# A change to a kernel

A Trainium2 kernel in raw Bass. Each change is traced through the code before it is run; then its result is given, and at the end why.

## The inputs

The reference program's inputs, by name, type and shape:

~~~text
L0_attn_x: float32 [16, 1024, 256]
L0_attn_Wq: float32 [128, 128]
L0_attn_Wk: float32 [128, 128]
L0_attn_Wv: float32 [128, 128]
L0_attn_Wo: float32 [256, 128]
L0_attn_bo: float32 [256]
L0_ffn_cn_w1: float32 [256, 256]
L0_ffn_cn_b1: float32 [256]
L0_ffn_cn_w2: float32 [256, 128]
L0_ffn_cn_b2: float32 [128]
L0_ffn_cn_w3: float32 [128, 64]
L0_ffn_cn_b3: float32 [64]
L0_ffn_cn_w4: float32 [64, 1]
L0_ffn_cn_b4: float32 [1]
L0_ffn_gc_w1: float32 [256, 128]
L0_ffn_gc_b1: float32 [128]
L0_ffn_gc_w2: float32 [128, 64]
L0_ffn_gc_b2: float32 [64]
L0_ffn_gc_w3: float32 [64, 1]
L0_ffn_gc_b3: float32 [1]
L0_ffn_adaptive_range: float32 [1]
~~~

## The kernel

This version passes the check below. Parts that the changes do not touch are left out, as marked.

~~~python
import itertools
from contextlib import ExitStack
import concourse.bass as bass
from concourse import mybir
F32 = mybir.dt.float32
BF16 = mybir.dt.bfloat16
ACT = mybir.ActivationFunctionType
ALU = mybir.AluOpType
AX = mybir.AxisListType
P = 128
BANK = 512
EPS = 1e-5
# ... lines 13 to 16 left out
NT = 8
NH = 2
TPH = 4
NG = 4
STEPS = 64
GROUPS = NH * NG
UNITS = 256
PER_GROUP = 32
ROWS = DH * len(TERMS)
MROWS = 3
SUM_PARTS = 2
SUM_ROWS = H * SUM_PARTS
# ... lines 29 to 45 left out
LEAD = 112
LEAD0 = 60
RELOAD = 12
LAY_COUPLING = (8, 11)
GIVE_X = 4
FACTORS, WHOLE, CROSS, KEEP = 2, tuple(range(5, 13)), (13, 14, 15, 16), 18
STORE, LOAD = 32, 40
STATS0, ROOT0, NORM0, TURN_X = (0, 1, 2, 3), 4, (5, 5, 5, 6), (7, 8)
PROJECT_QK, SPLIT, PROJECT_V = (17, 19, 21, 22), (20, 21, 23, 24), (26, 28)
INVERT, DIVIDE, WO, STATS1, ROOT1 = 1, (3, 3), (5, 5, 6, 6), (6, 6, 8, 9), 9
NORM1, ADD1, STATS2, ROOT2 = (11, 11, 12, 12), (13, 14, 15, 17), (16, 19, 19, 20), 19
NORM2, STATE = (22, 22, 23, 26), (26, 27, 28, 29)
# ... lines 58 to 68 stand in the diff
    HP = H // 2
    SCALE = 1.0 / float(E // H) ** 0.5
    MU = 2 * 2 * TPH
    assert (S, E, D // H) == (1024, 256, DH)
    x_dram = a["x"].rearrange("n (p t) e -> n p t e", p=P)
    out_dram = a["out"].rearrange("n (p t) e -> n p t e", p=P)
    with ExitStack() as ctx:
        def sb(name, shape, dt=F32):
            return ctx.enter_context(nc.sbuf_tensor(name, shape, dt))
        def sem(name):
            return ctx.enter_context(nc.semaphore(name))
        scoresT_ps = ctx.enter_context(nc.psum_tensor("scoresT_ps", [P, 4 * BANK], F32))
        ring_ps = ctx.enter_context(nc.psum_tensor("ring_ps", [P, RING * BANK], F32))
        heads_ps = ctx.enter_context(nc.psum_tensor("heads_ps", [P, BANK], F32))
        x_in = sb("x_in", [P, NT, E])
        x_sb = sb("x_sb", [P, NT, E])
        q_rows = sb("q_rows", [P, 2, HP, S], BF16)
        k_rows = sb("k_rows", [P, 2, HP, S], BF16)
        v_sb = sb("v_sb", [P, 2, NT, H, DH + 2])
        p_sb = sb("p_sb", [P, 2, 4, BANK])
        couple = sb("couple", [P, 4, BANK])
        headsT = sb("headsT", [P, NH, NG, BANK])
# ... lines 91 to 95 left out
        y_sb = sb("y_sb", [P, NT, E])
# ... lines 97 to 117 left out
        warm = sb("warm", [P, 1])
        max_parts = sb("max_parts", [P, 2, 2, MU])
        max_all = sb("max_all", [P, MU])
        max_rest = sb("max_rest", [P, MU])
        max_wide = sb("max_wide", [P, P], BF16)
        max_split = max_wide[:, 0:MROWS * MU].rearrange("p (s j q) -> p s j q", s=2 * 2, j=MROWS)
        max_rows = sb("max_rows", [P, 1, P], BF16)
        stats = [sb(f"stats{i}", [P, NT, (6, 6, 12)[i]]) for i in range(3)]
        moments = [sb(f"moments{i}", [P, NT, 2]) for i in range(3)]
        rstd = [sb(f"rstd{i}", [P, NT]) for i in range(3)]
        offset = [sb(f"offset{i}", [P, NT]) for i in range(3)]
        kappa = sb("kappa", [P, 2, 3, NT])
# ... lines 130 to 136 stand in the diff
        sums = sb("sums", [P, 2, NH])
        mean_g = sb("mean_g", [P, 2])
        hg1, hg2, tg = sb("hg1", [P, 1]), sb("hg2", [D // 2, 1]), sb("tg", [P, 1])
        first_weights, weights_loaded, x_in_loaded = sem("first_weights"), sem("weights_loaded"), sem("x_in_loaded")
        first_loaded = [sem(f"first_loaded{i}") for i in range(4)]
        x_loaded, mid_stored, out_stored = sem("x_loaded"), sem("mid_stored"), sem("out_stored")
        x_back, kappa_laid = sem("x_back"), [sem(f"kappa_laid{c}") for c in range(2)]
        rows_laid = [[sem(f"rows_laid{i}{g}") for g in range(NG)] for i in range(2)]
        pool_laid = [sem(f"pool_laid{g}") for g in range(NG)]
        max_turned, max_rows_laid = sem("max_turned"), sem("max_rows_laid")
        heads_laid, tail_laid, sums_given = sem("heads_laid"), sem("tail_laid"), sem("sums_given")
        sums_laid = [sem(f"sums_laid{h}") for h in range(NH)]
        scores_done, pv_done = sem("scores_done"), sem("pv_done")
        max_done = [sem(f"max_done{i}") for i in range(2)]
        ffn_done = [sem(f"ffn_done{k}") for k in range(2)]
        xT_done, qk_done, v_done = sem("xT_done"), sem("qk_done"), sem("v_done")
        wo_done = sem("wo_done")
        yT_done, g_done = sem("yT_done"), sem("g_done")
        exp_done, heads_evac = sem("exp_done"), sem("heads_evac")
        featx_ready, qk_evac, v_ready = sem("featx_ready"), sem("qk_evac"), sem("v_ready")
        state_ready = sem("state_ready")
        y_taken, mid_done = sem("y_taken"), sem("mid_done")
        g_act = sem("g_act")
        hid_done, coupled = [[sem(f"{name}{k}") for k in range(2)] for name in ("hid_done", "coupled")]
        norm_act = [sem(f"norm_act{i}") for i in range(3)]
        ones_laid = sem("ones_laid")
        const_dve, max_taken, max_joined = sem("const_dve"), sem("max_taken"), sem("max_joined")
        inverted, divided = sem("inverted"), sem("divided")
        mean_done = sem("mean_done")
        twist_b_done, state_b_done = [[sem(f"{name}{k}") for k in range(2)] for name in ("twist_b_done", "state_b_done")]
        stats_done = [sem(f"stats_done{i}") for i in range(3)]
        moments_done = [sem(f"moments_done{i}") for i in range(3)]
        const_pool, pool_step, max_cut = sem("const_pool"), sem("pool_step"), sem("max_cut")
        rest_done, low_done, added1 = sem("rest_done"), sem("low_done"), sem("added1")
# ... lines 171 to 176 stand in the diff
            "p (i j n) -> p i j n", i=2, j=4)]
        couples = [couple, k_rows[:, N % 2, 0:4, :].rearrange("p s n -> p (s n)").bitcast(F32).rearrange(
            "p (j n) -> p j n", j=4)]
        ones_rows = lambda side: k_rows[64 * side + 32:64 * side + 64, :, :, :].rearrange(
            "p s h n -> p (s h n)").bitcast(F32)
        def valid(b):
            return 0 <= b < N
        def units_until(count):
            return max(0, min(N * UNITS + LAY_AFTER + 1, count))
        def units_in_step(b, n, third):
            if b < 0:
# ... lines 188 to 211 left out
        def track(b):
            return (1, 0) if b == N - 1 else (0, b)
        def layer_bank(b, l, second=0):
            i = FIRST_BANK[l] + second
            return banks[RING - 1 + i] if b == N - 1 else scoresT_ps[:, i * BANK:(i + 1) * BANK]
# ... lines 217 to 223 left out
        def by_token(tile):
            return tile.rearrange("p (q t) -> p t q", t=TPH)
        def other_of(b):
            return state[:, b % 2, :, :].rearrange("p f (t e) -> p (f t) e", t=TPH)
        QUARTER = E // 4
        CROSSING = ((0, 2, ALU.add), (1, 3, ALU.subtract), (2, 0, ALU.subtract), (3, 1, ALU.add))
        def quarter(tile, first, last, q):
            return tile[:, first:last, q * QUARTER:(q + 1) * QUARTER]
        def sync_program(e):
# ... lines 233 to 238 left out
            def lay_max_rows(gi):
# ... lines 240 to 249 left out
                for side in range(2):
                    for two in range(2):
                        at, n = 64 * side + ROWS, MROWS * TPH * (2 * side + two)
                        e.dma_start(q_rows[at:at + MROWS, b % 2, 2 * g + two, h * BANK:(h + 1) * BANK],
                                    max_rows[n:n + MROWS * TPH, 0, :]).then_inc(max_rows_laid, 16)
            def lay_heads(b, group):
# ... lines 256 to 260 left out
                last = group == GROUPS - 1
                if g == NG - 1:
                    e.dma_start(sums_in[SUM_ROWS * h:SUM_ROWS * (h + 1), :],
                                headsT[DH:P:32, h, :, :]).then_inc(sums_given if last else heads_laid, 16)
                for i in range(4):
                    at = 32 * i + DH * g
                    e.dma_start(feat_h[at:at + DH, h * BANK:(h + 1) * BANK],
                                headsT[32 * i:32 * i + DH, h, g, :]).then_inc(tail_laid if last else heads_laid, 16)
            def lay_sums(b):
                e.wait_ge(inverted, b + 1)
                for h in range(NH):
                    for k in range(SUM_PARTS):
                        at = h * BANK + k * BANK // SUM_PARTS
                        rows = sums_in[SUM_ROWS * h + k:SUM_ROWS * (h + 1):SUM_PARTS, :]
                        e.dma_start(sums_h[:, at:at + BANK // SUM_PARTS],
                                    rows.unsqueeze(1).to_broadcast([H, DH, BANK // SUM_PARTS])).then_inc(sums_laid[h], 16)
# ... lines 277 to 289 left out
            def lay_first_rows(g):
                for part in range(3):
                    for i in range(2):
# ... lines 293 to 295 left out
                        for n in (n for n, term in enumerate(TERMS) if term[i] == part):
                            e.dma_start((q_rows, k_rows)[i][DH * n:DH * n + DH, 0, 2 * g:2 * g + 2, :],
                                        parts[16 * g:16 * g + 16, i, part, :]).then_inc(rows_laid[0][g], 16)
            for i in range(4):
                e.dma_start(x_in[:, 2 * i:2 * i + 2, :], x_dram[0][:, 2 * i:2 * i + 2, :]).then_inc(first_loaded[i], 16)
# ... lines 301 to 322 left out
            def load_x(b):
# ... lines 324 to 326 left out
                e.dma_start(x_in[:, :, :], x_dram[b]).then_inc(x_in_loaded, 16)
            def load_back(b):
                e.wait_ge(xT_done, 2 * min(b + 4, N))
# ... lines 330 to 332 left out
                e.dma_start(x_in[:, :, :], out_dram[b]).then_inc(x_back, 16)
            def lay_coupling(b, cycle, c):
                k, before = track(b)
# ... lines 336 to 341 left out
                e.dma_start(kappa[:, b % 2, cycle, TPH * c:TPH * (c + 1)],
                            couples[k][0:1, c, :]).then_inc(kappa_laid[c], 16)
            def store_out(b):
                e.wait_ge(out_made, b + 1)
                e.dma_start(out_dram[b], x_in[:, :, :]).then_inc(out_stored, 16)
# ... lines 347 to 349 left out
            def ending():
                b = N - 1
                lay_heads(b, GROUPS - 1)
                e.wait_ge(norm_act[2], 4 * b)
                e.wait_ge(mid_stored, 16 * b)
                e.dma_start(x_sb[:, :, :], x_dram[b]).then_inc(x_loaded, 16)
# ... lines 356 to 365 left out
                for i in range(4):
                    rows = slice(2 * i, 2 * i + 2)
                    e.wait_ge(end_added, 4 * (i // 2) + 4)
                    e.dma_start(out_dram[b][:, rows, :], other_of(b - 1)[:, rows, :]).then_inc(end_stored, 16)
            done = 0
            for b in range(-1, N):
# ... lines 372 to 375 left out
                for n in range(STEPS):
# ... lines 377 to 383 left out
                    if 0 <= b < N - 1:
                        for at in range(3 * n // 2, 3 * (n + 1) // 2):
                            lay_row(b + 1, at)
                    if valid(b) and n and n % NT == 0:
                        lay_heads(b, n // NT - 1)
                if b == N - 1:
                    ending()
                    break
                for j in range(BEATS):
# ... lines 393 to 399 left out
                    if valid(b) and j == GIVE_X:
                        if b:
                            e.wait_ge(norm_act[2], 4 * b)
                            e.wait_ge(mid_stored, 16 * b)
                        e.dma_start(x_sb[:, :, :], x_dram[b]).then_inc(x_loaded, 16)
                    if valid(b) and j == ADD1[3] + 1:
                        e.wait_ge(added1, 4 * (b + 1))
                        e.dma_start(out_dram[b], x_sb[:, :, :]).then_inc(mid_stored, 16)
# ... lines 408 to 414 left out
            e.wait_ge(mid_stored, 16 * (N - 1))
            e.wait_ge(out_stored, 16 * (N - 1))
            e.wait_ge(end_stored, 16 * 4)
        def tensor_program(e):
            turn, freed, turns = [0] * (RING + SPARE), [None] * (RING + SPARE), itertools.count(1)
            ring = [RING]
            def spare_banks(b):
                ring[0] = RING + SPARE
                if valid(b):
                    for i, last in ((RING, (exp_done, last_exp_before(b + 1))), (RING + 1, (heads_evac, GROUPS * (b + 1)))):
                        turn[i], freed[i] = next(turns), last
# ... lines 426 to 435 left out
            def max_units(done, upto):
                for u in range(done, upto):
                    if u < N * UNITS:
                        max_unit(u)
            def max_unit(u):
                b, h, g, two, qb, kh, side = unit_place(u)
                rows, slot, pair = slice(64 * side, 64 * side + ROWS), b % 2, 2 * g + two
# ... lines 443 to 445 left out
                e.matmul(ring_bank(max_taken, u + 1),
                         q_rows[rows, slot, pair, h * BANK + qb * P:h * BANK + (qb + 1) * P],
                         k_rows[rows, slot, pair, kh * BANK:(kh + 1) * BANK], start=True, stop=True).then_inc(max_done[side], 1)
            def scores(b, n, two):
                group, kb = n // NT, n % NT
# ... lines 451 to 459 left out
                for side in range(2):
                    rows = slice(64 * side, 64 * side + ROWS + MROWS)
                    m = e.matmul(scoresT_ps[:, (2 - 2 * two + side) * BANK:(3 - 2 * two + side) * BANK],
                                 k_rows[rows, slot, pair, kb * P:(kb + 1) * P],
                                 q_rows[rows, slot, pair, h * BANK:(h + 1) * BANK], start=True, stop=True)
                    m.then_inc(scores_done, 1)
            def weigh(b, n):
                group, kb = n // NT, n % NT
# ... lines 468 to 474 left out
                for j in range(4):
                    m = e.matmul(heads_ps[32 * j:32 * j + DH + 1, :], v_sb[:, b % 2, kb, 4 * (group % NG) + j, 0:DH + 1],
                                 p_sb[:, n % 2, j, :], start=(kb == 0), stop=(kb == NT - 1))
                m.then_inc(pv_done, 1)
            def turn_x(b, h):
                e.wait_ge(norm_act[0], 4 * b + 2 * h + 2)
                ps = misc_bank(featx_ready, 2 * b + h + 1)
                for t in range(h * TPH, (h + 1) * TPH):
                    m = e.transpose(ps[:, t % TPH * P:(t % TPH + 1) * P], x_in[:, t, 0:D], ident[:, :])
# ... lines 484 to 489 left out
            def project_v(b, h):
                ps = misc_bank(v_ready, 2 * b + h + 1)
                for t in range(h * TPH, (h + 1) * TPH):
                    m = e.matmul(ps[:, t % TPH * P:(t % TPH + 1) * P], feat_x[:, t * P:(t + 1) * P], wv[:, :],
                                 start=True, stop=True)
                m.then_inc(v_done, 1)
            def project_out(b, j):
                e.wait_ge(divided, 2 * b + j // 2 + 1)
                ps = misc_bank(y_taken, 4 * b + j + 1)
                for u in range(2):
                    m = e.matmul(ps[:, u * E:(u + 1) * E], feat_h[:, (2 * j + u) * P:(2 * j + u + 1) * P], wo[:, :],
                                 start=True, stop=True)
# ... lines 502 to 509 stand in the diff
                                    ident[:, :])
                m.then_inc(yT_done, 1)
            def global_net(b, beat):
                if beat == GLOBAL[0]:
                    e.wait_ge(mean_done, 2 * (b + 1))
                    ps = misc_bank(g_act, 3 * b + 1)
                    for k in range(2):
                        m = e.matmul(ps[:, 0:1], g1[:, k, :], mean_g[:, k:k + 1], start=(k == 0), stop=(k == 1))
                    m.then_inc(g_done, 1)
                if beat == GLOBAL[1]:
                    e.wait_ge(g_act, 3 * b + 1)
# ... lines 521 to 526 left out
            def coupling(b, cycle, l):
                layer, c, m = LAYERS[l]
                k, before = track(b)
# ... lines 530 to 533 left out
                elif b == N - 1 and freed[RING - 1 + FIRST_BANK[l]]:
# ... lines 535 to 553 left out
                if layer == 4:
                    e.wait_ge(hid_done[k], end_of(before, cycle, 3, c))
                    for s in range(2):
                        rows = slice(64 * s, 64 * s + 64)
                        o = e.matmul(layer_bank(b, l, s)[:, 0:HALF], w4_all[rows, :],
                                     hidden[k][rows, 1, 2 + c, 0:HALF], start=True, stop=True)
                o.then_inc(ffn_done[k], 1)
            def ending():
                b = N - 1
                ring[0] = RING - 1
                freed[RING], freed[RING + 1] = (exp_done, last_exp_before(N)), (heads_evac, GROUPS * N)
                for j in range(END_BEATS + 1):
                    for two, at in ((b - 1, j), (b, j - SHIFT)):
# ... lines 567 to 571 left out
                    for i in range(4):
                        if j == END_WO[i]:
                            project_out(b, i)
                        if j == END_STATE[i]:
# ... lines 576 to 579 left out
            for h in range(NH):
                turn_x(0, h)
            e.wait_ge(first_weights, 16 * 3)
            for i in range(2):
                for h in range(NH):
                    project_qk(0, i, h)
            for h in range(NH):
# ... lines 587 to 589 left out
            for b in range(-1, N):
# ... lines 591 to 610 left out
                if b == N - 1:
# ... lines 612 to 639 left out
        def scalar_program(e):
            def exp(b, n, two):
# ... lines 642 to 646 left out
                e.activation(p_sb[:, n % 2, 2 * two:2 * two + 2, :].rearrange("p h n -> p (h n)"),
                             scoresT_ps[:, (2 - 2 * two) * BANK:(4 - 2 * two) * BANK], ACT.Exp,
                             scale=SCALE).then_inc(exp_done, 1)
            def take_heads(b, n):
                group = n // NT
# ... lines 652 to 657 left out
            def normalize(i, dst, src, first, last):
                for t in range(first, last):
                    m = e.activation(dst(t), src(t), ACT.Identity, bias=offset[i][:, t:t + 1],
                                     scale=rstd[i][:, t:t + 1])
                m.then_inc(norm_act[i], 1)
# ... lines 663 to 667 left out
            def take_qk(b, i, h):
# ... lines 669 to 676 left out
                cols = slice(h * BANK, (h + 1) * BANK)
                ps = bank_of(qk_evac, 4 * b + 2 * i + h + 1)
                e.activation(proj_sb[h], ps, ACT.Copy)
                e.activation(parts[:, i, 0, cols], ps, ACT.Copy).then_inc(qk_evac, 1)
# ... lines 681 to 687 left out
            def take_v(b, h):
# ... lines 689 to 691 left out
                e.activation(v_sb[:, b % 2, h * TPH:(h + 1) * TPH, :, 0:DH],
                             bank_of(v_ready, 2 * b + h + 1).rearrange("p (t h d) -> p t h d", t=TPH, h=H),
                             ACT.Copy).then_inc(v_ready, 1)
            def take_state(b, i):
# ... lines 696 to 702 left out
                e.activation(by_token(state[:, b % 2, f, h * BANK:(h + 1) * BANK]),
                             bank_of(state_ready, 4 * b + i + 1).rearrange("p (t q) -> p t q", t=TPH), ACT.Copy,
                             accum_out=sums[:, f, h:h + 1]).then_inc(state_ready, 1)
            def global_net(b, beat):
# ... lines 707 to 712 left out
                if beat == GLOBAL[2]:
# ... lines 714 to 716 left out
                    e.activation(tg[:, :], bank_of(g_act, 3 * b + 3)[:, 0:1], ACT.Tanh, bias=gb3_half[:, 0:1],
                                 scale=0.5).then_inc(g_act, 1)
            def scale_coupling(b, cycle, l):
                c = LAYERS[l][1]
                k, before = track(b)
# ... lines 722 to 724 left out
                e.activation(couples[k][:, c, :], couples[k][:, c, :], ACT.Identity, bias=shift[k][:, 0:1],
                             scale=ar_token[:, 0:1]).then_inc(coupled[k], 1)
            def layer_out(b, cycle, l):
                layer, c, m = LAYERS[l]
                k, batches = track(b)
# ... lines 730 to 738 left out
                if layer == 4:
# ... lines 740 to 743 left out
                    if b or cycle:
                        e.wait_ge(kappa_laid[c], 16 * (3 * b + cycle))
                    if b == N - 1:
                        e.activation(couples[k][:, c, 0:HALF], layer_bank(b, l, 0)[:, 0:HALF], ACT.Tanh,
                                     bias=b4_half[:, 0:1], scale=0.5)
                        e.activation(couples[k][:, c, HALF:BANK], layer_bank(b, l, 1)[:, 0:HALF], ACT.Tanh,
                                     bias=b4_half[:, 0:1], scale=0.5).then_inc(hid_done[k], 1)
                    else:
                        e.activation(couples[k][:, c, :].rearrange("p (s n) -> p s n", s=2), coupling_banks(l), ACT.Tanh,
                                     bias=b4_half[:, 0:1], scale=0.5).then_inc(hid_done[k], 1)
                    if cycle < 2:
                        scale_coupling(b, cycle, l)
            e.wait_ge(rstd_done[0], 1)
            for i in range(4):
                normalize(0, lambda t: x_in[:, t, 0:D], lambda t: x_in[:, t, 0:D], 2 * i, 2 * i + 2)
            for h in range(NH):
# ... lines 760 to 766 left out
            split_mid(0, 1, 0)
            split_mid(0, 1, 1)
            for h in range(NH):
                take_v(0, h)
            def ending():
                b = N - 1
                for j in range(END_BEATS + 1):
                    for two, at in ((b - 1, j), (b, j - SHIFT)):
                        if 0 <= at < BEATS:
                            cycle, beat = divmod(at, CYCLE)
                            layer_out(two, cycle, beat)
# ... lines 778 to 790 stand in the diff
                    e.wait_ge(const_dve, 2)
                for n in range(STEPS):
                    for two in range(2):
                        if valid(b):
                            exp(b, n, two)
                    if valid(b) and n and n % NT == 0:
                        take_heads(b, n - 1)
                if valid(b):
                    take_heads(b, STEPS - 1)
                if b == N - 1:
                    ending()
                    break
                for j in range(BEATS):
# ... lines 804 to 810 left out
                    if valid(b + 2):
                        for i in range(4):
                            if j == NORM0[i]:
                                if i == 0:
                                    e.wait_ge(rstd_done[0], b + 3)
                                normalize(0, lambda t: x_in[:, t, 0:D], lambda t: x_in[:, t, 0:D], 2 * i, 2 * i + 2)
# ... lines 817 to 826 left out
                    if valid(b):
                        for i in range(4):
                            if j == NORM1[i]:
                                if i == 0:
                                    e.wait_ge(rstd_done[1], b + 1)
                                normalize(1, lambda t: y_sb[:, t, :], lambda t: y_sb[:, t, :], 2 * i, 2 * i + 2)
                            if j == NORM2[i]:
                                if i == 0:
                                    e.wait_ge(rstd_done[2], b + 1)
                                normalize(2, lambda t: y_sb[:, t, :], lambda t: x_sb[:, t, :], 2 * i, 2 * i + 2)
                        if j in STATE:
                            take_state(b, STATE.index(j))
        def vector_program(e):
            def max_units(done, upto):
                for u in range(done, upto):
                    if u < N * UNITS:
                        max_unit(u)
            def max_unit(u):
# ... lines 845 to 849 left out
                col = (side * 2 + two) * TPH + qb
# ... lines 851 to 858 left out
            def row_stats(i, src, first, last):
                for t in range(first, last):
                    m = e.bn_stats(stats[i][:, t, :], src(t))
                if last == NT:
                    m.then_inc(stats_done[i], 1)
            def row_moments(i, b):
                e.wait_ge(stats_done[i], b + 1)
                if b:
                    e.wait_ge(norm_act[i], 4 * b)
                for t in range(NT):
                    m = e.bn_aggr(moments[i][:, t, :], stats[i][:, t, :])
                m.then_inc(moments_done[i], 1)
            def split_rest(i, h):
# ... lines 872 to 874 left out
                e.tensor_tensor(rest_sb[h], bank_of(rest_done, 2 * i + h + 1), parts[:, i, 0, h * BANK:(h + 1) * BANK],
                                ALU.subtract).then_inc(rest_done, 1)
            def split_low(i, h):
                cols = slice(h * BANK, (h + 1) * BANK)
                e.wait_ge(mid_done, 2 * i + h + 1)
                e.tensor_tensor(parts[:, i, 2, cols], rest_sb[h], parts[:, i, 1, cols],
                                ALU.subtract).then_inc(low_done, 1)
# ... lines 882 to 890 left out
            def twist(b, cycle, c):
                k, before = track(b)
# ... lines 893 to 898 left out
            def update(b, cycle, c):
                k, before = track(b)
# ... lines 901 to 904 left out
                e.tensor_tensor(half, half, couples[k][:, 3, :], ALU.subtract).then_inc(state_b_done[k], 1)
            def mean(b):
                e.wait_ge(state_ready, 4 * (b + 1))
                e.tensor_tensor(mean_g[:, :], sums[:, :, 0], sums[:, :, 1], ALU.add).then_inc(mean_done, 1)
                e.wait_ge(mean_done, 2 * b + 1)
                e.tensor_scalar(mean_g[:, :], mean_g[:, :], 1.0 / S, None, ALU.mult).then_inc(mean_done, 1)
            def cycles(b, place):
                for at in range(2):
                    for c in range(NH):
# ... lines 914 to 917 left out
            def take_y(b, i):
                rows = slice(2 * i, 2 * i + 2)
                e.wait_ge(wo_done, 4 * b + i + 1)
                e.tensor_tensor(y_sb[:, rows, :], bank_of(y_taken, 4 * b + i + 1).rearrange("p (u e) -> p u e", u=2),
                                bo[:, :].unsqueeze(1).to_broadcast([P, 2, E]), ALU.add).then_inc(y_taken, 1)
            def stats_y(b, i):
                e.wait_ge(y_taken, 4 * b + i + 1)
                row_stats(1, lambda t: y_sb[:, t, :], 2 * i, 2 * i + 2)
                if i == 3:
                    row_moments(1, b)
            def stats_x(b, i):
# ... lines 929 to 931 left out
                for t in range(2 * i, 2 * i + 2):
                    e.bn_stats(stats[2][:, t, 0:6], x_sb[:, t, :].rearrange("p (q e) -> p q e", q=4)[:, 0:4:3, :])
                    m = e.bn_stats(stats[2][:, t, 6:12], x_sb[:, t, QUARTER:3 * QUARTER])
                if i == 3:
                    m.then_inc(stats_done[2], 1)
                    row_moments(2, b)
            def shift_and_scale(i, dst, src, first, last):
                for t in range(first, last):
                    m = e.tensor_scalar(dst(t), src(t), rstd[i][:, t:t + 1], offset[i][:, t:t + 1], ALU.mult, ALU.add)
                return m
            def end_y(b, i):
                take_y(b, i)
                e.wait_ge(y_taken, 4 * b + i + 1)
                row_stats(1, lambda t: y_sb[:, t, :], 2 * i, 2 * i + 2)
                if i == 3:
                    row_moments(1, b)
# ... lines 948 to 963 stand in the diff
                    if j == 0:
                        mean(b - 1)
                    if j == SHIFT:
                        mean(b)
                    if j == INVERT:
                        invert(b)
                    for h in range(NH):
                        if j == END_DIVIDE[h]:
                            divide(b, h)
                    for half in range(2):
                        cycles(b - 1, 2 * j + half)
                        cycles(b, 2 * (j - SHIFT) + half)
                    for i in range(4):
                        if j == END_Y[i]:
# ... lines 978 to 984 stand in the diff
                    e.wait_ge(scales_ready, N + h)
                    if h == 0:
# ... lines 987 to 993 stand in the diff
                    for to, come, op in CROSSING:
                        rows = quarter(other_of(b - 1), first, last, to)
                        e.tensor_tensor(rows, rows, quarter(y_sb, first, last, come), op).then_inc(end_added, 1)
            e.memset(sign[0:D // 2, :], 1.0)
            e.memset(sign[D // 2:D, :], -1.0)
            e.memset(heads_ps[:, :], 0.0)
            e.memset(max_wide[:, MROWS * MU:P], 0.0)
            e.memset(ones[:, :], 1.0).then_inc(const_dve, 1)
            for i in range(4):
                e.wait_ge(first_loaded[i], 16)
                row_stats(0, lambda t: x_in[:, t, :], 2 * i, 2 * i + 2)
            row_moments(0, 0)
            e.memset(ones_rows(1), MINUS_ONES).then_inc(ones_laid, 1)
            for i in range(2):
                for h in range(NH):
                    split_rest(i, h)
                for h in range(NH):
                    split_low(i, h)
            done = 0
            for b in range(-1, N):
                if b == -1:
# ... lines 1015 to 1022 left out
                    e.tensor_scalar(ar_third[:, :], ar[:, :], 0.3, None, ALU.mult)
# ... lines 1024 to 1030 left out
                if b == N - 1:
                    ending()
                    break
                for j in range(BEATS):
                    if valid(b - 1) and j == 0:
                        mean(b - 1)
                    if valid(b + 2) and j in STATS0:
# ... lines 1038 to 1040 left out
                        row_stats(0, lambda t: x_in[:, t, :], 2 * i, 2 * i + 2)
                        if i == 3:
                            row_moments(0, b + 2)
                    if valid(b):
                        if j == INVERT:
                            invert(b)
                        for h in range(NH):
# ... lines 1048 to 1064 left out
        def gpsimd_program(e):
            taken = [0]
            def finished(instruction):
                taken[0] += 1
                instruction.then_inc(pool_step, 1)
                e.wait_ge(pool_step, taken[0])
            def max_units(done, upto):
                for u in range(done, upto):
                    if (u + 1) % PER_GROUP == 0 and u < N * UNITS:
                        cut_max(u // PER_GROUP)
            def cut_max(gi):
                by_head = lambda tile: tile[:, :].rearrange("p (s q) -> p s q", q=TPH)
# ... lines 1077 to 1080 left out
                finished(e.tensor_copy(hi, by_head(max_all)))
                finished(e.tensor_tensor(by_head(max_rest), by_head(max_all), hi, ALU.subtract))
                finished(e.tensor_copy(mid, by_head(max_rest)))
                e.tensor_tensor(lo, by_head(max_rest), mid, ALU.subtract).then_inc(max_cut, 1)
            def row_rstd(i, b):
                e.wait_ge(moments_done[i], b + 1)
                finished(e.tensor_scalar(rstd[i][:, :], moments[i][:, :, 1], EPS, None, ALU.add))
                finished(e.tensor_tensor(rstd[i][:, :], rstd[i][:, :], minus_half[:, :], ALU.pow))
                finished(e.tensor_scalar(offset[i][:, :], moments[i][:, :, 0], -1.0, None, ALU.mult))
                e.tensor_tensor(offset[i][:, :], offset[i][:, :], rstd[i][:, :], ALU.mult).then_inc(rstd_done[i], 1)
            def add_rows(b, i):
                rows = slice(2 * i, 2 * i + 2)
                e.wait_ge(norm_act[1], 4 * b + i + 1)
                if i == 0:
                    e.wait_ge(x_loaded, 16 * (b + 1))
                e.tensor_tensor(x_sb[:, rows, :], x_sb[:, rows, :], y_sb[:, rows, :], ALU.add).then_inc(added1, 1)
            def split_rest(b, i, h):
# ... lines 1098 to 1100 left out
                e.tensor_tensor(rest_sb[h], proj_sb[h], parts[:, i, 0, h * BANK:(h + 1) * BANK],
                                ALU.subtract).then_inc(rest_done, 1)
            def split_low(b, i, h):
                cols = slice(h * BANK, (h + 1) * BANK)
                e.wait_ge(mid_done, 4 * b + 2 * i + h + 1)
                e.tensor_tensor(parts[:, i, 2, cols], rest_sb[h], parts[:, i, 1, cols],
                                ALU.subtract).then_inc(low_done, 1)
            def lay_first_rows(g):
                for part in range(3):
                    for i in range(2):
# ... lines 1111 to 1113 left out
                        for n in (n for n, term in enumerate(TERMS) if term[i] == part):
                            e.dma_start((q_rows, k_rows)[i][64 + DH * n:64 + DH * n + DH, 0, 2 * g:2 * g + 2, :],
                                        parts[64 + 16 * g:80 + 16 * g, i, part, :]).then_inc(pool_laid[g], 16)
            def twist(b, cycle, c):
                k, before = track(b)
# ... lines 1119 to 1124 left out
            def update(b, cycle, c):
                k, before = track(b)
# ... lines 1127 to 1130 left out
                e.tensor_tensor(half, half, couples[k][:, 2, :], ALU.add).then_inc(state_a_done[k], 1)
            def cycles(b, place):
                for at in range(2):
                    for c in range(NH):
# ... lines 1135 to 1138 left out
            def make_shift(b):
                k, before = track(b)
                e.wait_ge(g_act, 3 * (b + 1))
                if 0 < b < N - 1:
                    e.wait_ge(coupled[0], 4 * b)
                e.tensor_scalar(shift_token[k][:, :], tg[:, :], ar_rest[:, 0:1], 0.1, ALU.mult, ALU.add)
                finished(e.tensor_scalar(shift[k][:, :], tg[:, :], ar_global[:, 0:1], tenth[:, 0:1], ALU.mult,
                                         ALU.add))
                e.sem_inc(shift_ready, 1)
            def keep(b):
                r, off, cross, spread = (kept[:, b % 2, i, :] for i in range(4))
                d, d2 = parts_of_mean[:, 0, :], parts_of_mean[:, 1, :]
                e.wait_ge(rstd_done[2], b + 1)
                e.tensor_tensor(d, stats[2][:, :, 7], stats[2][:, :, 1], ALU.subtract)
                e.tensor_tensor(d2, stats[2][:, :, 10], stats[2][:, :, 4], ALU.subtract)
                e.tensor_tensor(spread, rstd[2][:, :], rstd[2][:, :], ALU.mult)
                e.tensor_copy(off, offset[2][:, :])
                finished(e.tensor_copy(r, rstd[2][:, :]))
                e.tensor_tensor(spread, spread, moments[2][:, :, 1], ALU.mult)
                finished(e.tensor_tensor(d, d, d2, ALU.add))
# ... lines 1159 to 1205 stand in the diff
                m = e.tensor_tensor(quarter(x_in, 0, NT, to), quarter(x_in, 0, NT, to), quarter(other_of(b), 0, NT, come), op)
                finished(m)
                if i == 3:
                    e.sem_inc(out_made, 1)
            def ending():
                b = N - 1
                for j in range(END_BEATS + 1):
                    if j == GLOBAL[2]:
                        make_shift(b - 1)
                    if j == GLOBAL[2] + SHIFT:
                        make_shift(b)
                    for half in range(2):
                        cycles(b - 1, 2 * j + half)
                        cycles(b, 2 * (j - SHIFT) + half)
                    if j == END_ROOT1:
                        row_rstd(1, b)
                    if j == END_ROOT2:
                        row_rstd(2, b)
                    if j == END_KEEP:
                        keep(b)
                    if j == END_FACTORS:
                        factors(b - 1, 0, NT)
                    for t in range(NT):
                        if j == END_WHOLE[t]:
                            whole_rows(b - 1, t)
                    for i in range(4):
# ... lines 1232 to 1238 stand in the diff
                            pattern=[[-1, P]], channel_multiplier=1).then_inc(const_pool, 1)
            e.wait_ge(const_pool, 2)
            e.memset(minus_half[:, :], -0.5)
            e.memset(v_sb[:, :, :, :, DH:DH + 1], 1.0).then_inc(const_pool, 1)
            e.wait_ge(const_pool, 3)
            e.memset(ones_rows(0), MINUS_ONES).then_inc(const_pool, 1)
            e.wait_ge(const_pool, 4)
            row_rstd(0, 0)
            lay_first_rows(0)
            done = 0
            for b in range(-1, N):
                for n in range(STEPS):
# ... lines 1251 to 1253 left out
                    if valid(b - 2):
                        if n == FACTORS:
                            factors(b - 2, 0, NT)
# ... lines 1257 to 1262 left out
                if b == N - 1:
# ... lines 1264 to 1337 left out
~~~

## The check

Each version is built for the chip and then run in the instruction-level simulator with its race detector on. The run must end, and the outputs must be finite and agree with the reference within bounds. A version can fail by a data race, a semaphore race, a deadlock, NaN or inf, wrong values, a read of memory that it has not written, or a refusal by the build. The simulator fills memory that was never written with NaN and refuses most reads of bytes that still belong to an earlier tile.

## Change 1, to the kernel above

~~~diff
--- before.py
+++ after.py
@@ -58,11 +58,11 @@
 GLOBAL = (1, 2, 4)
 TWIST_A, UPDATE_A = (9, 16), (14, 16)
 TWIST_B, UPDATE_B = (14, 18), (15, 19)
-SHIFT = 32
+SHIFT = 30
 END_BEATS = SHIFT + BEATS
-END_DIVIDE, END_WO, END_Y, END_ROOT1 = (1, 2), (5, 5, 5, 7), (6, 6, 6, 7), 12
-END_NORM1, END_ROOT2, END_NORM2, END_STATE = (12, 14, 15, 18), 19, (20, 21, 24, 26), (23, 25, 25, 26)
-END_KEEP, END_FACTORS, END_WHOLE, END_CROSS = 20, 22, (32, 33, 35, 36, 39, 43, 44, 47), (52, 55, 55, 59)
+END_DIVIDE, END_WO, END_Y, END_ROOT1 = (3, 3), (5, 5, 5, 7), (5, 5, 6, 7), 12
+END_NORM1, END_ROOT2, END_NORM2, END_STATE = (12, 13, 14, 15), 17, (18, 20, 22, 22), (25, 26, 26, 27)
+END_KEEP, END_FACTORS, END_WHOLE, END_CROSS = 20, 25, (32, 33, 33, 39, 39, 43, 47, 47), (51, 55, 55, 59)
 def attention_ffn_program(nc, a):
     N, S, E = a["x"].shape
     D = E // 2
@@ -130,7 +130,8 @@
         kept = sb("kept", [P, 2, 4, NT])
         parts_of_mean = sb("parts_of_mean", [P, 2, NT])
         factor = sb("factor", [P, 6, NT])
-        scales = sb("scales", [P, 4, NT])
+        scaled, growth, term = sb("scaled", [P, 6, NT]), sb("growth", [P, NT]), sb("term", [P, 2, NT])
+        scales = sb("scales", [P, 5, NT])
         ar_third, ar_rest = sb("ar_third", [P, 1]), sb("ar_rest", [P, 1])
         shift_token = [sb(f"shift_token{k}", [P, 1]) for k in range(2)]
         minus_half = sb("minus_half", [P, NT])
@@ -171,6 +172,7 @@
         shift_ready, scales_ready, out_made, moments_kept = (
             sem("shift_ready"), sem("scales_ready"), sem("out_made"), sem("moments_kept"))
         twist_a_done, state_a_done = [[sem(f"{name}{k}") for k in range(2)] for name in ("twist_a_done", "state_a_done")]
+        end_norm = sem("end_norm")
         end_whole, end_cross, end_added, end_stored = sem("end_whole"), sem("end_cross"), sem("end_added"), sem("end_stored")
         rstd_done = [sem(f"rstd_done{i}") for i in range(3)]
         hidden = [p_sb, q_rows[:, N % 2, :, :].rearrange("p s n -> p (s n)").bitcast(F32).rearrange(
@@ -502,8 +504,11 @@
                 m.then_inc(wo_done, 1)
             def turn_state(b, i):
                 h, f = i // 2, i % 2
-                if f == 0:
+                if f == 0 and b < N - 1:
                     e.wait_ge(norm_act[2], 4 * b + 2 * h + 2)
+                if f == 0 and b == N - 1:
+                    e.wait_ge(norm_act[2], 4 * b + h + 1)
+                    e.wait_ge(end_norm, h + 1)
                 ps = misc_bank(state_ready, 4 * b + i + 1)
                 for t in range(h * TPH, (h + 1) * TPH):
                     m = e.transpose(ps[:, t % TPH * P:(t % TPH + 1) * P], y_sb[:, t, f * P:(f + 1) * P],
@@ -778,13 +783,21 @@
                             if cycle == 0:
                                 global_net(two, beat)
                     for i in range(4):
+                        if j == END_NORM1[i]:
+                            if i == 0:
+                                e.wait_ge(rstd_done[1], b + 1)
+                            normalize(1, lambda t: y_sb[:, t, :], lambda t: y_sb[:, t, :], 2 * i, 2 * i + 2)
+                        if j == END_NORM2[i] and i % 2:
+                            if i == 1:
+                                e.wait_ge(rstd_done[2], b + 1)
+                            normalize(2, lambda t: y_sb[:, t, :], lambda t: x_sb[:, t, :], 2 * i, 2 * i + 2)
                         if j == END_STATE[i]:
                             take_state(b, i)
                 for h in range(NH):
                     e.wait_ge(scales_ready, N + h)
                     for t in range(h * TPH, (h + 1) * TPH):
                         m = e.activation(y_sb[:, t, :], x_sb[:, t, :], ACT.Identity, bias=scales[:, 3, t:t + 1],
-                                         scale=scales[:, 1, t:t + 1])
+                                         scale=scales[:, 2, t:t + 1])
                     m.then_inc(end_cross, 1)
             for b in range(-1, N):
                 if b == 0:
@@ -948,16 +961,14 @@
             def end_norm1(b, i):
                 rows = slice(2 * i, 2 * i + 2)
                 if i == 0:
-                    e.wait_ge(rstd_done[1], b + 1)
                     e.wait_ge(x_loaded, 16 * (b + 1))
-                shift_and_scale(1, lambda t: y_sb[:, t, :], lambda t: y_sb[:, t, :], 2 * i, 2 * i + 2).then_inc(norm_act[1], 1)
                 e.wait_ge(norm_act[1], 4 * b + i + 1)
                 e.tensor_tensor(x_sb[:, rows, :], x_sb[:, rows, :], y_sb[:, rows, :], ALU.add).then_inc(added1, 1)
                 stats_x(b, i)
             def end_norm2(b, i):
                 if i == 0:
                     e.wait_ge(rstd_done[2], b + 1)
-                shift_and_scale(2, lambda t: y_sb[:, t, :], lambda t: x_sb[:, t, :], 2 * i, 2 * i + 2).then_inc(norm_act[2], 1)
+                shift_and_scale(2, lambda t: y_sb[:, t, :], lambda t: x_sb[:, t, :], 2 * i, 2 * i + 2).then_inc(end_norm, 1)
             def ending():
                 b = N - 1
                 for j in range(END_BEATS + 1):
@@ -978,7 +989,7 @@
                             end_y(b, i)
                         if j == END_NORM1[i]:
                             end_norm1(b, i)
-                        if j == END_NORM2[i]:
+                        if j == END_NORM2[i] and i % 2 == 0:
                             end_norm2(b, i)
                 for h in range(NH):
                     first, last = h * TPH, (h + 1) * TPH
@@ -987,7 +998,7 @@
                         e.wait_ge(out_made, N - 1)
                     for t in range(first, last):
                         m = e.tensor_scalar(other_of(b - 1)[:, t, :], x_sb[:, t, :], scales[:, 0, t:t + 1],
-                                            scales[:, 2, t:t + 1], ALU.mult, ALU.add)
+                                            scales[:, 1, t:t + 1], ALU.mult, ALU.add)
                     m.then_inc(end_whole, 1)
                     e.wait_ge(end_whole, h + 1)
                     e.wait_ge(end_cross, h + 1)
@@ -1159,47 +1170,55 @@
                 finished(e.tensor_scalar(d, d, 0.25, None, ALU.mult))
                 finished(e.tensor_tensor(cross, d, r, ALU.mult))
                 e.sem_inc(moments_kept, 1)
-            def factors(b, first, last):
+            def early_factors(b, first, last):
                 cols = slice(first, last)
-                k1, k2, k3 = (kappa[:, b % 2, i, cols] for i in range(3))
-                r, off, cross, spread = (kept[:, b % 2, i, cols] for i in range(4))
-                f = [factor[:, i, cols] for i in range(6)]
-                whole, turned, whole_off, turned_off = (scales[:, i, cols] for i in range(4))
+                wide = [P, 3, last - first]
+                k1, k2 = (kappa[:, b % 2, i, cols] for i in range(2))
+                spread, f0, f1, g = kept[:, b % 2, 3, cols], term[:, 0, cols], term[:, 1, cols], growth[:, cols]
+                rows = kept[:, b % 2, 0:3, cols]
+                for c in range(first // TPH, last // TPH):
+                    e.wait_ge(kappa_laid[c], 16 * (3 * b + 2))
+                e.tensor_tensor(f1, k1, k2, ALU.add)
+                finished(e.tensor_tensor(f0, k1, k2, ALU.mult))
+                finished(e.tensor_scalar(f0, f0, -1.0, 1.0, ALU.mult, ALU.add))
+                e.tensor_tensor(factor[:, 0:3, cols], rows, f0.unsqueeze(1).to_broadcast(wide), ALU.mult)
+                finished(e.tensor_tensor(factor[:, 3:6, cols], rows, f1.unsqueeze(1).to_broadcast(wide), ALU.mult))
+                e.tensor_tensor(f0, f0, f0, ALU.mult)
+                finished(e.tensor_tensor(f1, f1, f1, ALU.mult))
+                finished(e.tensor_tensor(f0, f0, f1, ALU.add))
+                finished(e.tensor_tensor(g, f0, spread, ALU.mult))
+            def late_factors(b, first, last):
+                cols, n = slice(first, last), last - first
+                k3, g = kappa[:, b % 2, 2, cols], growth[:, cols]
+                square, inverse = term[:, 0, cols], term[:, 1, cols]
+                whole, turned, cross = scales[:, 0:2, cols], scales[:, 2:5, cols], scales[:, 4, cols]
                 for c in range(first // TPH, last // TPH):
                     e.wait_ge(kappa_laid[c], 16 * 3 * (b + 1))
-                e.tensor_tensor(f[0], k1, k2, ALU.mult)
-                finished(e.tensor_tensor(f[1], k1, k2, ALU.add))
-                e.tensor_scalar(k3, k3, ar_third[:, 0:1], shift_token[track(b)[0]][:, 0:1], ALU.mult, ALU.add)
-                finished(e.tensor_scalar(f[0], f[0], -1.0, 1.0, ALU.mult, ALU.add))
-                e.tensor_tensor(f[2], f[1], k3, ALU.mult)
-                finished(e.tensor_tensor(f[3], f[0], k3, ALU.mult))
-                e.tensor_tensor(f[0], f[0], f[2], ALU.subtract)
-                finished(e.tensor_tensor(f[1], f[1], f[3], ALU.add))
-                e.tensor_tensor(f[2], f[0], f[0], ALU.mult)
-                e.tensor_tensor(f[3], f[1], f[1], ALU.mult)
-                finished(e.tensor_tensor(f[4], f[1], cross, ALU.mult))
-                e.tensor_tensor(f[5], f[4], f[4], ALU.mult)
-                finished(e.tensor_tensor(f[2], f[2], f[3], ALU.add))
-                finished(e.tensor_tensor(f[2], f[2], spread, ALU.mult))
-                finished(e.tensor_tensor(f[2], f[2], f[5], ALU.subtract))
-                finished(e.tensor_scalar(f[2], f[2], 0.0, EPS, ALU.max, ALU.add))
-                finished(e.tensor_tensor(f[2], f[2], minus_half[:, cols], ALU.pow))
-                e.tensor_tensor(f[0], f[0], f[2], ALU.mult)
-                e.tensor_tensor(f[1], f[1], f[2], ALU.mult)
-                finished(e.tensor_tensor(f[4], f[4], f[2], ALU.mult))
-                e.tensor_tensor(whole, f[0], r, ALU.mult)
-                e.tensor_tensor(turned, f[1], r, ALU.mult)
-                e.tensor_tensor(turned_off, f[1], off, ALU.mult)
-                finished(e.tensor_tensor(f[3], f[0], off, ALU.mult))
-                e.tensor_scalar(whole, whole, 1.0, None, ALU.add)
-                finished(e.tensor_tensor(whole_off, f[3], f[4], ALU.subtract))
+                finished(e.tensor_scalar(k3, k3, ar_third[:, 0:1], shift_token[track(b)[0]][:, 0:1], ALU.mult, ALU.add))
+                e.tensor_tensor(square, k3, k3, ALU.mult)
+                finished(e.tensor_tensor(scaled[:, :, cols], factor[:, :, cols], k3.unsqueeze(1).to_broadcast([P, 6, n]), ALU.mult))
+                e.tensor_tensor(square, square, g, ALU.mult)
+                finished(e.tensor_tensor(turned, factor[:, 3:6, cols], scaled[:, 0:3, cols], ALU.add))
+                e.tensor_tensor(square, square, g, ALU.add)
+                finished(e.tensor_tensor(inverse, cross, cross, ALU.mult))
+                finished(e.tensor_tensor(square, square, inverse, ALU.subtract))
+                finished(e.tensor_scalar(square, square, 0.0, EPS, ALU.max, ALU.add))
+                e.tensor_tensor(inverse, square, minus_half[:, cols], ALU.pow)
+                finished(e.tensor_tensor(whole, factor[:, 0:2, cols], scaled[:, 3:5, cols], ALU.subtract))
+                finished(e.tensor_tensor(scales[:, 1, cols], scales[:, 1, cols], cross, ALU.subtract))
+                e.tensor_tensor(scales[:, 2:4, cols], scales[:, 2:4, cols], inverse.unsqueeze(1).to_broadcast([P, 2, n]), ALU.mult)
+                finished(e.tensor_tensor(whole, whole, inverse.unsqueeze(1).to_broadcast([P, 2, n]), ALU.mult))
+                finished(e.tensor_scalar(scales[:, 0, cols], scales[:, 0, cols], 1.0, None, ALU.add))
                 e.sem_inc(scales_ready, 1)
+            def factors(b, first, last):
+                early_factors(b, first, last)
+                late_factors(b, first, last)
             def whole_rows(b, t):
                 if t == 0:
                     e.wait_ge(x_back, 16 * (b + 1))
-                finished(e.tensor_scalar(other_of(b)[:, t, :], x_in[:, t, :], scales[:, 1, t:t + 1], scales[:, 3, t:t + 1],
+                finished(e.tensor_scalar(other_of(b)[:, t, :], x_in[:, t, :], scales[:, 2, t:t + 1], scales[:, 3, t:t + 1],
                                          ALU.mult, ALU.add))
-                finished(e.tensor_scalar(x_in[:, t, :], x_in[:, t, :], scales[:, 0, t:t + 1], scales[:, 2, t:t + 1],
+                finished(e.tensor_scalar(x_in[:, t, :], x_in[:, t, :], scales[:, 0, t:t + 1], scales[:, 1, t:t + 1],
                                          ALU.mult, ALU.add))
             def cross_rows(b, i):
                 to, come, op = CROSSING[i]
@@ -1232,7 +1251,9 @@
                         if j == END_CROSS[i]:
                             cross_rows(b - 1, i)
                 for h in range(NH):
-                    factors(b, h * TPH, (h + 1) * TPH)
+                    early_factors(b, h * TPH, (h + 1) * TPH)
+                for h in range(NH):
+                    late_factors(b, h * TPH, (h + 1) * TPH)
             e.memset(ident[:, :], 0.0).then_inc(const_pool, 1)
             e.wait_ge(const_pool, 1)
             e.affine_select(out=ident[:, :], in_=ident[:, :], compare_op=ALU.not_equal, fill=1.0, base=0,
~~~

### Trace

1. Hunks in order.
 - Constants: SHIFT 32 to 30, and new END_* beats for the last batch.
 - Buffers: `scaled` [P,6,NT], `growth` [P,NT] and `term` [P,2,NT] are new; `scales` grows from 4 to 5 rows.
 - New semaphore `end_norm`.
 - `turn_state`: for b = N-1 it waits on `norm_act[2]` and `end_norm`.
 - Scalar ending: takes norm1 for i = 0..3 and norm2 for i = 1, 3; its final activation reads `scales` row 2.
 - Vector `end_norm1` loses its normalize and a wait; `end_norm2` increments `end_norm`, and is called for even i only.
 - Vector's final scaling reads `scales` row 1 as bias.
 - Pool `factors` splits into `early_factors` and `late_factors`; `whole_rows` is re-indexed; the ending calls early, early, late, late.

2. Algebra. `kept` rows 0:3 are r, off, cross; row 3 is spread. With f0 = 1-k1k2 and f1 = k1+k2, `factor[0:3]` = f0·(r, off, cross) and `factor[3:6]` = f1·(r, off, cross). The old code formed F0 = f0-f1k3 and F1 = f1+f0k3. New `turned` = factor[3:6]+k3·factor[0:3] = F1·(r, off, cross), landing in scales rows 2, 3, 4. `whole` = factor[0:2]-k3·factor[3:5] = F0·(r, off), rows 0, 1. Then row 1 loses row 4, rows 0..3 are multiplied by the inverse root, and row 0 gains 1. The old whole_off was F0·inv·off - F1·cross·inv; it matches.

3. Variance. Old: (F0²+F1²)·spread - (F1·cross)². F0²+F1² = (f0²+f1²)(1+k3²). New: g = (f0²+f1²)·spread, `square` = k3²·g + g, minus cross² from row 4 before scaling. Identical, and the clamp plus EPS follows as before.

4. Do all readers follow the new row order? `whole_rows` uses 2, 3 for the turned part and 0, 1 for the whole. Vector uses 0, 1. Scalar has scale row 2, bias `scales[:, 3, ...]`. Consistent; F is not raised here.

5. Pool ordering inside `early_factors`. f1 and f0 are written, the second under `finished`; the next reads come after that wait. factor[0:3] reads f0 and finished factor[3:6] reads f1; only then does `e.tensor_tensor(f0, f0, f0, ALU.mult)` overwrite f0. f1 is squared under `finished`, then the sum, then g, each finished. An unfinished instruction is always followed by a finished one before its result is used; each covers the same partitions. The Trainium skill's GPSIMD page states that a core takes up instruction N+1 when its share of N is done, and warns only about reading another core's partitions. All these operands stay in their own partitions.

6. Pool ordering inside `late_factors`. k3 finished; square and scaled are independent; square·g runs beside `turned`, disjoint. `square + g` runs after turned finished; `inverse = cross*cross` needs row 4, finished. Then subtract, clamp. `inverse = pow(square)` runs beside `whole`, which touches rows 0:2 only. Row 1 minus row 4 comes after that finish. The multiplies touch 2:4 and 0:2, disjoint, and the last is finished before the +1, which is finished before `sem_inc(scales_ready, 1)`. No unordered pair.

7. Two halves in the ending: early(0:4), early(4:8), late(0:4), late(4:8). Does the second early spoil the first's state? `term`, `growth`, `factor`, `scaled` and `scales` are all sliced by `cols`, so 4:8 does not touch 0:4. g is per column and survives to late. While late(4:8) writes scales, Scalar and Vector read columns 0:4 after `scales_ready` N. Disjoint bytes.

8. The new wait `16 * (3 * b + 2)` on `kappa_laid[c]`: can the cycle-2 DMA's increments meet it early? Scalar's layer 4 in cycle 2 writes `couples` only after `e.wait_ge(kappa_laid[c], 16 * (3 * b + cycle))`, that is 16(3b+2), and the cycle-2 DMA reads that result; lines 336 to 341 with its wait are left out. Taking that data dependence as kept, the cycle-1 increments are complete before cycle 2's DMA starts. With batch N-1 starting, its first layer 4 waits 16·3(N-1), so N-2's DMAs are all in. One meaning per value.

9. Operands. `f0.unsqueeze(1).to_broadcast(wide)` is [P,1,4 or 8] to [P,3,n], matching `rows` [P,3,n]; `inverse` goes to [P,2,n]. All are SBUF, fp32 and partition-first, legal for Pool. Every row of the new buffers is written before it is read: scaled 0:6 in one instruction, scales 0..4 by whole and turned. Growth is 192+32+64+32 = 320 bytes a partition; the total cannot be formed because allocations are left out.

10. norm1 moved to Scalar. The removed block held `rstd_done[1]`; Scalar has `if i == 0: e.wait_ge(rstd_done[1], b + 1)`. rstd follows moments, which follow every y row's statistics, so the in-place write to y_sb follows take_y and bn_stats. Vector's add waits `norm_act[1]` 4b+i+1, now incremented once per i by Scalar, with `x_loaded` kept. Beats are equal on both sides: 12, 13, 14, 15.

11. norm2 split. Vector i = 0, 2 writes rows 0-1 and 4-5; Scalar i = 1, 3 writes 2-3 and 6-7. Each side's first call waits `rstd_done[2]` b+1, which follows all adds and statistics, so y_sb reads by the adds and x_sb writes are past. turn_state h = 0 needs norm_act[2] 4b+1 and end_norm 1; h = 1 needs 4b+2 and end_norm 2. Scalar's first trip gives 4b+1, its second 4b+2. Vector gives 1, then 2. Exact. `norm_act[2]` now ends at 4N-2; is 4N awaited anywhere? Printed waits use 4*b, at most 4(N-1); in the ending `e.wait_ge(norm_act[2], 4 * b)`. Lines 356 to 365 are left out.

12. Cycles among the queues. Vector's y statistics end at beat 7; Pool's row_rstd(1) at 12; Scalar norm1 at 12 follows. Pool before 12 needs couplings of cycle 0 and the global net's `g_act`, produced by earlier Scalar beats. Vector's stats_x end at 15, Pool's root2 is at 17, Vector norm2 at 18 and Scalar at 20. Pool by beat 17 has reached half-beat 35. If CYCLE is 10 (its line is left out), it needs cycle 1's c = 0 coupling, while c = 1 starts at 36, after the root. Scalar reaches that coupling before its blocking beat 20. State transposes at 25..27 follow norm2 at 22. Nothing closes.

13. Banks. END_WO puts three project_out at beat 5; if the ring leaves two banks, the third needs take_y(0), which Vector issues at beat 5 after divides at 3. Vector waits on nothing later there. With two banks, END_STATE's second turn at 26 and the one at 27 are freed by Scalar's take_state at 25 and 26 in the same order.

14. Pool blocks in factors(b-1) at beat 25 until cycle 2's kappa is laid. Does that coupling need Pool beyond 25? Its state comes from cycle 1 updates, half-beat 36, beat 18. make_shift(b) at 34 serves only batch N-1, and whole_rows starts at 32. keep(N-1) at 20 uses the other slot. No circle.

15. SHIFT = 30: the last state copy is at 27, mean(b) at 30, global at 31. mean waits `state_ready` 4N, given by then. Last cross is 59; END_BEATS is 30+BEATS, and STATE 29 forces BEATS ≥ 30, so the loop to END_BEATS includes 59.

16. Weighing: no printed line yields a fault. The riskiest access is Scalar's norm2 write to y_sb beside Vector's, closed by `e.wait_ge(rstd_done[2], b + 1)` and the paired waits in turn_state. Residual risk lies in left-out waits of the sync ending and space. The forecast is that it passes.

Verdict before the run: it passes the check (chance of passing: 83 in 100).

### Result

The version passed the check. It also gave the right result on a Trainium2 chip.

## Why change 1 passed

A near version deadlocked:

~~~text
DeadlockException: Deadlock detected!
simulate(): machine quiescent with 10 timeline(s) still parked — deadlock:
  Core 0: ACT waits for PE, PE waits for ACT.
  Core 0: ACT is stuck at I-35619 (Activation, kernel.py:708): yT_done (Sem142) is 62 and must be >= 63. PE I-27151 (Matmult, kernel.py:514) would add 1, but comes 4 instructions after I-27147, where PE is stuck; 1 more instruction would add to it.
  Core 0: PE is stuck at I-27147 (EventSemaphore, just before kernel.py:514): norm_act2 (Sem159) is 61 and must be >= 62. ACT I-35626 (Activation, kernel.py:665) would add 1, but comes 5 instructions after I-35619, where ACT is stuck.
[cut]
~~~

From that version to this one:

~~~diff
--- before.py
+++ after.py
@@ -59,9 +59,9 @@
 TWIST_A, UPDATE_A = (9, 16), (14, 16)
 TWIST_B, UPDATE_B = (14, 18), (15, 19)
-SHIFT = 32
+SHIFT = 30
 END_BEATS = SHIFT + BEATS
-END_DIVIDE, END_WO, END_Y, END_ROOT1 = (1, 2), (5, 5, 5, 7), (6, 6, 6, 7), 12
-END_NORM1, END_ROOT2, END_NORM2, END_STATE = (12, 14, 15, 18), 19, (20, 21, 24, 26), (23, 25, 25, 26)
-END_KEEP, END_FACTORS, END_WHOLE, END_CROSS = 20, 22, (32, 33, 35, 36, 39, 43, 44, 47), (52, 55, 55, 59)
+END_DIVIDE, END_WO, END_Y, END_ROOT1 = (3, 3), (5, 5, 5, 7), (5, 5, 6, 7), 12
+END_NORM1, END_ROOT2, END_NORM2, END_STATE = (12, 13, 14, 15), 17, (18, 20, 22, 22), (25, 26, 26, 27)
+END_KEEP, END_FACTORS, END_WHOLE, END_CROSS = 20, 25, (32, 33, 33, 39, 39, 43, 47, 47), (51, 55, 55, 59)
 def attention_ffn_program(nc, a):
     N, S, E = a["x"].shape
~~~

The order most easily broken is on the Scalar queue in the last batch. With this change Scalar itself makes the odd norm2 blocks, and the h = 1 state transposes wait for both through `e.wait_ge(norm_act[2], 4 * b + h + 1)`. Scalar then copies those transposes in `take_state`. So `normalize(2, ...)` for i = 3 must precede `take_state` for i = 2.

Here `END_NORM2` is `(18, 20, 22, 22)` and `END_STATE` is `(25, 26, 26, 27)`: i = 3 is normalized at beat 22 and the first h = 1 copy comes at 26.

The near version keeps `(20, 21, 24, 26)` and `(23, 25, 25, 26)`. Its copy i = 2, at 25, stands before norm2 i = 3, at 26. The message shows exactly that. PE waits for `norm_act2` 62 = 4·15 + 1 + 1 and sees 61, from i = 1 alone. ACT is parked at the Activation that needs `yT_done` 63 = 4·15 + 3, ahead of its own increment of `norm_act2`.

The rule is that a wait must not stand on an in-order queue ahead of the instruction that leads to its fulfilment. The Trainium skill's PSUM page calls ScalarE's queue strict FIFO; the cycle itself comes from the message and the code.

The trace in hindsight. The forecast was right. Step 12 decided it: "State transposes at 25..27 follow norm2 at 22", though it did not single out Scalar waiting on its own later instruction. Step 11 is false in "Printed waits use 4*b, at most 4(N-1)": `turn_state` prints `4 * b + h + 1`, which reaches 4N-2, or 62 in the near run. Its answer stands: no printed wait asks for 4N.

Step 12's `CYCLE` of 10 is a guess that step 14's half-beat 36 shares. Step 13's bank count is a guess, and steps 8 and 11 rest on left-out lines. The pass settles, for this version, the doubts about the sync ending, the space and the queue cycles.

To carry over. When an in-order engine takes over work that another engine's input waits for, check that the new instruction stands ahead of that same engine's wait on the other engine's result, beat by beat in the schedule constants.
